# A change to a kernel

A Trainium2 kernel in raw Bass. Each change is traced through the code before it is run; then its result is given, and at the end why.

## The inputs

From the reference program:

~~~python
kernel_name = 'mk_adaln_ffn_d2_seqx_r8_5d3135'
~~~

The reference program's inputs, by name, type and shape:

~~~text
x: float32 [128, 32, 512]
cond_128: float32 [128, 128]
fside_S_0: float32 [32]
L0_cond_W0: float32 [128, 128]
L0_cond_b0: float32 [128]
L0_cond_W1: float32 [128, 128]
L0_cond_b1: float32 [128]
L0_cond_W2: float32 [128, 8]
L0_cond_b2: float32 [8]
L0_cond_weight: float32 [8, 32, 32, 1]
L0_cond_bias_k: float32 [8, 32]
L0_ffn_W_base: float32 [512, 512]
L0_ffn_b_base: float32 [512]
L0_ffn_enc0: float32 [32, 512]
L0_ffn_enc1: float32 [8, 512]
L0_ffn_coefs0: float32 [3, 512, 32]
L0_ffn_coefs1: float32 [3, 512, 8]
L0_ffn_mask0: bool [3, 512, 32]
L0_ffn_mask1: bool [3, 512, 8]
L1_cond_weight: float32 [32, 8, 9]
L1_cond_c_weight: float32 [32, 128]
L1_ffn_w1: float32 [1376, 512]
L1_ffn_w2: float32 [512, 1376]
L1_ffn_w3: float32 [1376, 512]
~~~

## The kernel

This version passes the check below. Parts that the changes do not touch are left out, as marked.

~~~python
import concourse.bass as bass
from concourse import mybir
from contextlib import ExitStack
FP32 = mybir.dt.float32
BF16 = mybir.dt.bfloat16
ALU = mybir.AluOpType
ACT = mybir.ActivationFunctionType
AX = mybir.AxisListType
P = 128
BATCH, CH, H = 128, 32, 512
PH = 4
Q = H // PH
TB = P // CH
TILES = BATCH // TB
KATT = 8
EXPERTS = 3
RANK = 40
GROUPS, TAPS = 4, 9
GC = CH // GROUPS
SLOTS = TAPS + 2 * (PH - 1)
HID = 1376
HK = (HID + P - 1) // P
HL = HID - (HK - 1) * P
CHUNKS = [(0, 464), (464, 464), (928, 448)]
NC = len(CHUNKS)
CW = 464
EGROUPS = [(0, 4), (4, 8), (8, HK)]
COND_OPS = 3 * P + KATT + CH + 2
COND_ROWS = H + CH + KATT
EPS = 1e-5
MAGIC = 12582912.0
U1, U2 = 4, 2
STAGE0 = 21
def build(nc, x, cond_ops, cond_rows, expert_ops, wbT, enc, coefs, masks, fT, convw, fw1, fw3, fw2, out):
    ctx = ExitStack()
    with ctx:
        def sb(name, shape, dt):
            return ctx.enter_context(nc.sbuf_tensor(name, shape, dt))
        def sem(name):
            return ctx.enter_context(nc.semaphore(name))
# ... lines 41 to 44 left out
        step = sb("step", [P, TILES], FP32)
        ident = sb("ident", [P, P], FP32)
        identb = sb("identb", [P, P], BF16)
        wsum = sb("wsum", [P, 3, 2], FP32)
        wtot = sb("wtot", [P, 3, 2], FP32)
        wmean = sb("wmean", [P, 3], FP32)
        whalf = sb("whalf", [P, 2, 3], FP32)
        REGION = 10240
        region = sb("region", [P, REGION], FP32)
        used = [0]
        def cut(n):
            used[0] += n
            assert used[0] <= REGION, used[0]
            return region[:, used[0] - n:used[0]]
        mixw = cut(TILES * P).rearrange("p (t c) -> p t c", t=TILES)
        rows6 = cut(TILES * P // 2).bitcast(BF16)
        weff = cut(PH * H).rearrange("p (r n) -> p r n", r=PH)
        xs = cut(U1 * H).rearrange("p (s r q) -> p s r q", s=U1, r=PH)
        used1 = used[0]
        used[0] = 0
        gate = cut(2 * HID).rearrange("p (s n) -> p s n", s=2)
        g = cut(2 * HID).rearrange("p (s n) -> p s n", s=2)
        gmag = cut(HID)
        gq = cut(HID).bitcast(BF16).rearrange("p (s n) -> p s n", s=2)
        hT = cut(HK * P).bitcast(BF16).rearrange("p (s k c) -> p s k c", s=2, k=HK)
        used[0] = used1
        yT = [sb(f"yT{s}", [P, PH, P], FP32) for s in range(2)]
        x1p = [sb(f"x1p{s}", [P, TB, Q + 2], FP32) for s in range(2)]
        toep = sb("toep", [P, SLOTS, CH], FP32)
        zmax = sb("zmax", [P, P], FP32)
        mraw = sb("mraw", [P, 1], FP32)
        step1 = sb("step1", [P, 1], FP32)
        scale = sb("scale", [P, 2], FP32)
        srep = sb("srep", [P, P], FP32)
        zs = sb("zs", [P, PH, P], FP32)
        neg = sb("neg", [P, HID], BF16)
        ft_sb = x1_all[:, 0:4, :]
        wb_sb = x1_all[:, 4:8, :]
        cf_sb = x1_all[:, 9, 0:EXPERTS * PH * RANK].rearrange("p (e n) -> p e n", e=EXPERTS)
        mcf = x1_all[:, 8, 0:EXPERTS * PH * RANK].rearrange("p (e n) -> p e n", e=EXPERTS)
        cfs = x1_all[:, 10, 0:2 * PH * RANK].rearrange("p (a n) -> p a n", a=2)
        mk_sb = x1_all[:, 15, H // 2:H // 2 + EXPERTS * PH * RANK // 4].bitcast(mybir.dt.uint8).rearrange("p (e n) -> p e n", e=EXPERTS)
# ... lines 87 to 99 left out
        ones1 = x1_all[0:1, 13, 384:512]
        cr_sb = x1_all[0:1, 17:19, :].rearrange("p a n -> p (a n)")[:, 0:COND_ROWS]
        bb_sb, fs_sb, b2_sb = cr_sb[:, 0:H], cr_sb[:, H:H + CH], cr_sb[:, H + CH:COND_ROWS]
        enc_sb = x1_all[0:RANK, 14, :]
        g_sb = x1_all[0:RANK, 11, :]
# ... lines 105 to 111 left out
        bbr = x1_all[0:1, 19:20, :]
        bbs = x1_all[0:1, 20, :].bitcast(BF16)[:, 0:H]
        bbs2 = x1_all[0:1, 20, :].bitcast(BF16)[:, H:2 * H]
        bbs3 = x1_all[0:1, 15, :].bitcast(BF16)
        bb3 = sb("bb3", [P, H], BF16)
        sel = sb("sel", [P, 2, P], BF16)
        stage = x1_all[:, STAGE0:TILES, :].rearrange("p t n -> p (t n)")[:, 0:PH * HID]
        stage2 = x1_all[:, STAGE0:TILES, :].rearrange("p t n -> p (t n)")[:, 0:HK * H]
        ps = ctx.enter_context(nc.psum_tensor("ps", [P, 8, 512], FP32))
        gT = ps[:, 4:7, 0:4 * P // 2].bitcast(BF16)
        ld_cond = sem("ld_cond")
        ld_fold = sem("ld_fold")
        ld_wb = sem("ld_wb")
        ld_rows1 = sem("ld_rows1")
        ld_exp = sem("ld_exp")
        ld_conv = sem("ld_conv")
        ld_rows = sem("ld_rows")
        zeroed = sem("zeroed")
        dve0 = sem("dve0")
        h1_mm, h1_act, h2_mm, h2_act = sem("h1_mm"), sem("h1_act"), sem("h2_mm"), sem("h2_act")
        ctx_mm, logit_mm, exp_act = sem("ctx_mm"), sem("logit_mm"), sem("exp_act")
        attT_mm, aggb_mm, aggw_mm = sem("attT_mm"), sem("aggb_mm"), sem("aggw_mm")
        nmax_done, att_done, attT_done, cb_done = sem("nmax_done"), sem("att_done"), sem("attT_done"), sem("cb_done")
        bb_done, cfs_done, g_mm, g_ev = sem("bb_done"), sem("cfs_done"), sem("g_mm"), sem("g_ev")
        weff_mm, weff_ev, mix_ev, ctx_ev = sem("weff_mm"), sem("weff_ev"), sem("mix_ev"), sem("ctx_ev")
        ld_w = sem("ld_w")
        w_abs = sem("w_abs")
        pool0 = sem("pool0")
# ... lines 140 to 142 left out
        w_free = sem("w_free")
        x_loaded = [sem(f"x_loaded{s}") for s in range(U1)]
        shuffled = [sem(f"shuffled{s}") for s in range(2)]
        yT_mm, yT_ev = sem("yT_mm"), sem("yT_ev")
        x1_mm, x1_done = sem("x1_mm"), sem("x1_done")
        z_mm, zmax_done, zmaxT_mm = sem("z_mm"), sem("zmax_done"), sem("zmaxT_mm")
        mraw_done, step_done, scale_done = sem("mraw_done"), sem("step_done"), sem("scale_done")
        srep_mm, srep_done, zs_done, zq_done = sem("srep_mm"), sem("srep_done"), sem("zs_done"), sem("zq_done")
        steps_kept = sem("steps_kept")
        gpart_done = sem("gpart_done")
        deq_done, rowdeq_done = sem("deq_done"), sem("rowdeq_done")
        up_mm, gate_done, g_done = sem("up_mm"), sem("gate_done"), sem("g_done")
        gmax_done, gstep_done, gscale_done, gdeq_done = sem("gmax_done"), sem("gstep_done"), sem("gscale_done"), sem("gdeq_done")
        gmag_done, gq_done, hT_mm, hT_done = sem("gmag_done"), sem("gq_done"), sem("hT_mm"), sem("hT_done")
        down_mm, y_done, stored = sem("down_mm"), sem("y_done"), sem("stored")
        deq = sb("deq", [P, TILES, 2], FP32)
        rowdeq = sb("rowdeq", [P, 2, 2], FP32)
        gmax = sb("gmax", [P, NC], FP32)
        gst = sb("gst", [P, 2, 4], FP32)
        def weight_parts(w):
# ... lines 163 to 167 left out
            return parts + [(HL, stage2[0:HL, (HK - 1) * H:HK * H], down_q[0:HL, HK - 1, :], H)]
        def mix_copy(copy, oq, j):
            src = ps[CH * oq:CH * oq + CH, 0:2, :].rearrange("p k n -> p (k n)").rearrange(
                "p (g t j) -> p g t j", t=TILES, j=TB)[:, :, :, j]
            dst = mixw[CH * j:CH * j + CH, :, j * CH + oq:(j + 1) * CH:4].rearrange("p t g -> p g t")
            return copy(dst, src)
        block = ctx.enter_context(nc.Block())
        @block.sync
        def _(sp):
            sp.dma_start(co_sb, cond_ops).then_inc(ld_cond, 16)
            sp.dma_start(cr_sb, cond_rows).then_inc(ld_rows1, 16)
            sp.dma_start(eo_sb, expert_ops).then_inc(ld_exp, 16)
            for t in range(U1):
                sp.dma_start(xs[:, t], x[t]).then_inc(x_loaded[t], 16)
            sp.wait_ge(zeroed, 1)
            sp.wait_ge(bb_done, 1)
            for k, part in enumerate((bbs, bbs2, bbs3[:, 0:H])):
                sp.dma_start(bb3[k:k + 1, :], part).then_inc(ld_rows, 16)
            sp.wait_ge(cb_done, 1)
            for a in range(2):
                for k in range(3):
                    sp.dma_start(rows6[3 * a + k:3 * a + k + 1, :].rearrange("p (b o) -> p b o", b=BATCH),
                                 cbs[:, k, a, :]).then_inc(ld_rows, 16)
            def shuffle(k, u):
                d = 2 + u
                s, tile = d % 2, 4 * k + d
                sp.wait_ge(x1_done, tile + 1)
                for b in range(TB):
                    sp.dma_start(x1p[s][:, b, 1:Q + 1],
                                 x1_all[b * CH:(b + 1) * CH, tile, :]).then_inc(shuffled[s], 16)
                if not (isinstance(k, int) and tile + U1 >= TILES):
                    sp.dma_start(xs[:, d % U1], x[tile + U1]).then_inc(x_loaded[d % U1], 16)
# ... lines 200 to 206 left out
            with sp.Fori(0, TILES) as t:
                sp.wait_ge(y_done, t + 1)
                sp.dma_start(out[t], x1_all[:, t, :]).then_inc(stored, 16)
            sp.wait_ge(stored, 16 * TILES)
        @block.gpsimd
        def _(pool):
            n = [0]
            def link(ins):
                n[0] += 1
                ins.then_inc(pool0, 1)
                pool.wait_ge(pool0, n[0])
            nc.gpsimd.memset(bb3[:], 0.0)
            link(nc.gpsimd.memset(rows6, 0.0))
            nc.gpsimd.memset(ones1, 1.0)
            nc.gpsimd.memset(sel[:], 0.0).then_inc(pool0, 1)
            n[0] += 1
            nc.gpsimd.memset(ident[:], 0.0).then_inc(pool0, 1)
            n[0] += 1
            pool.wait_ge(pool0, n[0])
            nc.gpsimd.memset(sel[0:3, 0, :], 1.0)
            link(nc.gpsimd.memset(sel[0:6, 1, :], 1.0))
            nc.gpsimd.memset(sel[0:3, 1, :], 0.0)
            link(nc.gpsimd.affine_select(out=ident[:], in_=ident[:], compare_op=ALU.not_equal, fill=1.0,
                                         base=0, pattern=[[-1, P]], channel_multiplier=1))
            link(nc.gpsimd.memset(toep[:], 0.0))
            link(nc.gpsimd.tensor_copy(identb[:], ident[:]))
            nc.gpsimd.memset(mixw, 0.0)
            nc.gpsimd.memset(x1p[0][:], 0.0)
            nc.gpsimd.memset(x1p[1][:], 0.0)
            link(nc.gpsimd.memset(wsum[:], 0.0))
            nc.gpsimd.nop().then_inc(zeroed, 1)
            above = 0
            for w in range(3):
                pool.wait_ge(w_abs, 2 * (w + 1))
                link(nc.gpsimd.partition_all_reduce(wtot[:, w, :], wsum[:, w, :], P, bass.bass_isa.ReduceOp.add))
                link(nc.gpsimd.tensor_tensor(wmean[:, w:w + 1], wtot[:, w, 0:1], wtot[:, w, 1:2], ALU.add))
# ... lines 243 to 254 left out
        def _(act):
            def weight_load(w):
                src = (fw1, fw3, fw2)[w]
                if w < 2:
                    for r in range(PH):
                        act.dma_start(stage[:, r * HID:(r + 1) * HID], src[:, r, :]).then_inc(ld_w, 16)
                else:
                    full = (HK - 1) * P
                    act.dma_start(stage2[:, 0:(HK - 1) * H].rearrange("p (k n) -> p k n", n=H),
                                  src[0:full, :].rearrange("(k p) n -> p k n", p=P)).then_inc(ld_w, 16)
                    act.dma_start(stage2[0:HL, (HK - 1) * H:HK * H], src[full:HID, :]).then_inc(ld_w, 16)
            def weight_sum(w):
                if w < 2:
                    act.wait_ge(ld_w, 16 * PH * (w + 1))
                    nc.scalar.activation(up_q[w][:].rearrange("p r n -> p (r n)"), stage, ACT.Abs,
                                         accum_out=wsum[:, w, 0:1]).then_inc(w_abs, 2)
                else:
                    act.wait_ge(ld_w, 16 * (2 * PH + 2))
                    nc.scalar.activation(down_q[:, 0:HK - 1, :].rearrange("p k n -> p (k n)"),
                                         stage2[:, 0:(HK - 1) * H], ACT.Abs, accum_out=wsum[:, 2, 0:1]).then_inc(w_abs, 1)
                    nc.scalar.activation(down_q[0:HL, HK - 1, :], stage2[0:HL, (HK - 1) * H:HK * H], ACT.Abs,
                                         accum_out=wsum[0:HL, 2, 1:2]).then_inc(w_abs, 1)
            def weight_signs(w):
                act.wait_ge(w_half, w + 1)
                for rows, src, dst, width in weight_parts(w):
                    nc.scalar.activation(dst, src, ACT.Sign, bias=whalf[0:rows, 1, w:w + 1]).then_inc(w_sign, 1)
                    signs[0] += 1
                    act.wait_ge(w_sign, signs[0])
                    nc.scalar.activation(dst, dst, ACT.Relu).then_inc(w_above, 1)
            signs = [0]
            act.dma_start(cf_sb, coefs).then_inc(ld_fold, 16)
            act.dma_start(mk_sb, masks).then_inc(ld_fold, 16)
            act.dma_start(ft_sb, fT).then_inc(ld_fold, 16)
            act.dma_start(enc_sb, enc).then_inc(ld_fold, 16)
            act.dma_start(wb_sb, wbT).then_inc(ld_wb, 16)
            weight_load(0)
            act.wait_ge(ld_cond, 16)
            act.wait_ge(h1_mm, 1)
            nc.scalar.activation(h1_sb, ps[:, 6, 0:BATCH], ACT.Gelu, bias=b0_sb).then_inc(h1_act, 1)
            act.wait_ge(h2_mm, 1)
            nc.scalar.activation(h2_sb, ps[:, 6, 128:256], ACT.Gelu, bias=b1_sb).then_inc(h2_act, 1)
            act.wait_ge(zeroed, 1)
            for r in range(PH):
                for gr in range(GROUPS):
                    p0 = gr * GC * PH + r
                    act.dma_start(toep[p0:p0 + (GC - 1) * PH + 1:PH, PH - 1 + r:PH - 1 + r + TAPS, gr * GC:(gr + 1) * GC],
                                  convw[gr]).then_inc(ld_conv, 16)
            act.wait_ge(nmax_done, 1)
            nc.scalar.activation(e_sb, ps[:, 7, 0:KATT], ACT.Exp, bias=nmax, accum_out=esum).then_inc(exp_act, 1)
            act.wait_ge(aggw_mm, 1)
            for oq in (2, 3):
                for j in range(TB):
                    mix_copy(nc.scalar.copy, oq, j).then_inc(mix_ev, 1)
            weight_sum(0)
            for w in range(3):
                weight_signs(w)
                if w < 2:
                    act.wait_ge(w_free, w + 1)
                    weight_load(w + 1)
                    weight_sum(w + 1)
            def silu(k, u, c):
                t = 2 * k + u
                c0, width = CHUNKS[c]
                bank = 2 * ((NC * u + c) % 2)
                act.wait_ge(up_mm, NC * t + c + 1)
                if c == 0:
                    act.wait_ge(rowdeq_done, t + 1)
# ... lines 322 to 335 left out
            def act_step(k, u, first=False):
                silu(k, u, 0)
                silu(k, u, 1)
                if not first:
                    evacuate(*((k, 0) if u else (k - 1, 1)))
                silu(k, u, 2)
# ... lines 342 to 348 left out
        def _(dve):
            n = [0]
            def link(ins):
                n[0] += 1
                ins.then_inc(dve0, 1)
                dve.wait_ge(dve0, n[0])
            V = nc.vector
            dve.wait_ge(ld_rows1, 16)
            link(V.tensor_copy(bbs, bb_sb))
            link(V.tensor_tensor(bbr[:, 0, :], bb_sb, bbs, ALU.subtract))
            link(V.tensor_copy(bbs2, bbr[:, 0, :]))
            link(V.tensor_tensor(bbr[:, 0, :], bbr[:, 0, :], bbs2, ALU.subtract))
            V.tensor_copy(bbs3[:, 0:H], bbr[:, 0, :]).then_inc(bb_done, 1)
            dve.wait_ge(ld_fold, 64)
            link(V.tensor_tensor(mcf, cf_sb, mk_sb, ALU.mult))
            link(V.tensor_tensor(cfs[:, 1, :], mcf[:, 0, :], mcf[:, 1, :], ALU.add))
            V.tensor_tensor(cfs[:, 0, :], cfs[:, 1, :], mcf[:, 2, :], ALU.add).then_inc(cfs_done, 1)
            dve.wait_ge(logit_mm, 1)
            V.tensor_reduce(nmax, ps[:, 7, 0:KATT], AX.X, ALU.max, negate=True).then_inc(nmax_done, 1)
            dve.wait_ge(g_mm, 1)
            V.tensor_copy(g_sb, ps[0:RANK, 4, :]).then_inc(g_ev, 1)
            dve.wait_ge(exp_act, 1)
            link(V.reciprocal(einv, esum))
            V.tensor_scalar(att, e_sb, einv, None, ALU.mult).then_inc(att_done, 1)
            dve.wait_ge(attT_mm, 1)
            V.tensor_copy(attT, ps[0:KATT, 7, 128:256]).then_inc(attT_done, 1)
            dve.wait_ge(ld_wb, 16)
            for r in range(PH):
                dve.wait_ge(weff_mm, r + 1)
                V.tensor_tensor(weff[:, r, :], ps[:, r, :], wb_sb[:, r, :], ALU.add).then_inc(weff_ev, 1)
            dve.wait_ge(aggb_mm, 1)
            link(V.tensor_copy(cbv, ps[:, 5, 0:2 * CH]))
            v = cbv.rearrange("p (a n) -> p a n", a=2)
            link(V.tensor_copy(cbs[:, 0], v))
            link(V.tensor_tensor(cbr[:, :, 0:CH], v, cbs[:, 0], ALU.subtract))
            link(V.tensor_copy(cbs[:, 1], cbr[:, :, 0:CH]))
            link(V.tensor_tensor(cbr[:, :, CH:2 * CH], cbr[:, :, 0:CH], cbs[:, 1], ALU.subtract))
            V.tensor_copy(cbs[:, 2], cbr[:, :, CH:2 * CH]).then_inc(cb_done, 1)
            dve.wait_ge(zeroed, 1)
            dve.wait_ge(aggw_mm, 1)
            for oq in (0, 1):
                for j in range(TB):
                    mix_copy(V.tensor_copy, oq, j).then_inc(mix_ev, 1)
            dve.wait_ge(ld_rows, 16 * 9)
            def absmax_z(k, d):
                t = 4 * k + d
                dve.wait_ge(z_mm, t + 1)
                V.tensor_reduce(zmax[:].rearrange("p (b c) -> p b c", b=TB),
                                ps[:, 4 + d % 2, :].rearrange("p (b r c) -> p b c r", b=TB, r=PH),
                                AX.X, ALU.max, apply_absolute_value=True).then_inc(zmax_done, 1)
            def row_scale(k, d):
                t = 4 * k + d
                dve.wait_ge(zmaxT_mm, t + 1)
                V.tensor_reduce(mraw[:], ps[:, 6 + d % 2, 0:P], AX.X, ALU.max).then_inc(mraw_done, 1)
                dve.wait_ge(mraw_done, t + 1)
                V.tensor_scalar(step1[:], mraw[:], EPS, 1.0 / 127.0, ALU.max, ALU.mult).then_inc(step_done, 1)
                dve.wait_ge(step_done, t + 1)
                V.reciprocal(scale[:, d % 2:d % 2 + 1], step1[:]).then_inc(scale_done, 1)
                V.tensor_copy(step[:, bass.ds(t, 1)], step1[:]).then_inc(steps_kept, 1)
            def add_residual(k, d):
                t = 4 * k + d
                dve.wait_ge(x1_mm, t + 1)
                V.tensor_tensor(x1_all[:, t, :], ps[:, 2 + d % 2, :],
                                xs[:, d % U1].rearrange("p r q -> p (r q)"), ALU.add).then_inc(x1_done, 1)
            def evac_y(k, d):
                t = 4 * k + d
                dve.wait_ge(yT_mm, t + 1)
                V.tensor_copy(yT[d % 2][:].rearrange("p r c -> p (r c)"), ps[:, d % 2, :]).then_inc(yT_ev, 1)
            def quantise_z(k, d):
                t = 4 * k + d
                dve.wait_ge(srep_mm, t + 1)
                V.tensor_copy(srep[:], ps[:, 6 + d % 2, 128:256]).then_inc(srep_done, 1)
                dve.wait_ge(srep_done, t + 1)
                V.tensor_tensor(zs[:].rearrange("p r (b c) -> p b r c", b=TB),
                                ps[:, 4 + d % 2, :].rearrange("p (b r c) -> p b r c", b=TB, r=PH),
                                srep[:].rearrange("p (b one c) -> p b one c", b=TB, one=1).to_broadcast([P, TB, PH, CH]),
                                ALU.mult).then_inc(zs_done, 1)
                dve.wait_ge(zs_done, t + 1)
                V.tensor_scalar(zq_all[:, t].rearrange("p r c -> p (r c)"), zs[:].rearrange("p r c -> p (r c)"),
                                MAGIC, MAGIC, ALU.add, ALU.subtract).then_inc(zq_done, 1)
            def dve_step(k, d, b=True, a=True, q=True):
                if q:
                    absmax_z(k, d - 2)
                    row_scale(k, d - 2)
                if b:
                    add_residual(k, d)
                if a:
                    evac_y(k, d + 1)
                if q:
                    quantise_z(k, d - 2)
            evac_y(0, 0)
            dve_step(0, 0, q=False)
            dve_step(0, 1, q=False)
            with dve.Fori(0, 4) as k:
# ... lines 443 to 448 left out
            dve_step(7, 2)
            dve_step(7, 3, a=False)
            dve_step(7, 4, b=False, a=False)
            dve_step(7, 5, b=False, a=False)
            dve.wait_ge(steps_kept, TILES)
            V.tensor_scalar(deq[:, :, 0], step[:], wmean[:, 0:1], None, ALU.mult).then_inc(deq_done, 1)
            V.tensor_scalar(deq[:, :, 1], step[:], wmean[:, 1:2], None, ALU.mult).then_inc(deq_done, 1)
            dve.wait_ge(deq_done, 2)
            def row_factors(k, u):
                t = 2 * k + u
                V.tensor_copy(rowdeq[:, u, :], deq[:, t, :]).then_inc(rowdeq_done, 1)
            def gated(k, u, c):
                t = 2 * k + u
                c0, width = CHUNKS[c]
                bank = 2 * ((NC * u + c) % 2) + 1
                if c == 0:
                    dve.wait_ge(rowdeq_done, t + 1)
                dve.wait_ge(gate_done, NC * t + c + 1)
                if c == 0 and not (isinstance(k, int) and t < 2):
                    dve.wait_ge(gq_done, t - 1)
                V.scalar_tensor_tensor(g[:, u, c0:c0 + width], ps[:, bank, 0:width], rowdeq[:, u, 1:2],
                                       gate[:, u, c0:c0 + width], ALU.mult, ALU.mult).then_inc(g_done, 1)
                dve.wait_ge(g_done, NC * t + c + 1)
                V.tensor_reduce(gmax[:, c:c + 1], g[:, u, c0:c0 + width], AX.X, ALU.max,
                                apply_absolute_value=True).then_inc(gpart_done, 1)
            def quantise_g(k, u):
                t = 2 * k + u
                dve.wait_ge(gpart_done, NC * (t + 1))
                V.tensor_reduce(gst[:, u, 0:1], gmax[:], AX.X, ALU.max).then_inc(gmax_done, 1)
                dve.wait_ge(gmax_done, t + 1)
                V.tensor_scalar(gst[:, u, 1:2], gst[:, u, 0:1], EPS, 1.0 / 127.0, ALU.max, ALU.mult).then_inc(gstep_done, 1)
                dve.wait_ge(gstep_done, t + 1)
                V.reciprocal(gst[:, u, 2:3], gst[:, u, 1:2]).then_inc(gscale_done, 1)
                dve.wait_ge(gscale_done, t + 1)
                if not (isinstance(k, int) and t < 2):
                    dve.wait_ge(hT_mm, NC * (t - 1))
                V.tensor_scalar(gmag, g[:, u, :], gst[:, u, 2:3], MAGIC, ALU.mult, ALU.add).then_inc(gmag_done, 1)
                dve.wait_ge(gmag_done, t + 1)
                V.tensor_scalar(gq[:, u, :], gmag, MAGIC, None, ALU.subtract).then_inc(gq_done, 1)
                V.tensor_scalar(gst[:, u, 3:4], gst[:, u, 1:2], wmean[:, 2:3], None, ALU.mult).then_inc(gdeq_done, 1)
            def finish(k, u):
                t = 2 * k + u
                dve.wait_ge(down_mm, t + 1)
                dve.wait_ge(gdeq_done, t + 1)
                V.scalar_tensor_tensor(x1_all[:, t, :], ps[:, 7, :], gst[:, u, 3:4], x1_all[:, t, :],
                                       ALU.mult, ALU.add).then_inc(y_done, 1)
            def dve_step2(k, u, first=False, last=False):
                for c in range(NC):
                    gated(k, u, c)
                if not last:
                    row_factors(*((k + 1, 0) if u else (k, 1)))
                quantise_g(k, u)
                if not first:
                    finish(*((k, 0) if u else (k - 1, 1)))
            row_factors(0, 0)
            dve_step2(0, 0, first=True)
            dve_step2(0, 1)
            with dve.Fori(1, TILES // 2 - 1) as k:
                dve_step2(k, 0)
# ... lines 508 to 512 left out
        def _(pe):
            mm = nc.tensor.matmul
            pe.wait_ge(ld_cond, 16)
            mm(ps[:, 6, 0:BATCH], w0_sb, cond_sb, start=True, stop=True).then_inc(h1_mm, 1)
            pe.wait_ge(zeroed, 1)
            pe.wait_ge(ld_rows1, 16)
            mm(ps[:, 5, CH:2 * CH], cond_sb, cw_sb, start=True, stop=False)
            mm(ps[:, 5, CH:2 * CH], ones1, fs_sb, start=False, stop=True).then_inc(ctx_mm, 1)
            pe.wait_ge(h1_act, 1)
            mm(ps[:, 6, 128:256], w1c_sb, h1_sb, start=True, stop=True).then_inc(h2_mm, 1)
            pe.wait_ge(cfs_done, 1)
            pe.wait_ge(ld_fold, 64)
            for c in range(PH):
                last = mm(ps[0:RANK, 4, :], cfs[:, 0, c * RANK:(c + 1) * RANK], ft_sb[:, c, :],
                          start=(c == 0), stop=(c == PH - 1))
            last.then_inc(g_mm, 1)
            pe.wait_ge(h2_act, 1)
            mm(ps[:, 7, 0:KATT], h2_sb, w2c_sb, start=True, stop=False)
            mm(ps[:, 7, 0:KATT], ones1, b2_sb, start=False, stop=True).then_inc(logit_mm, 1)
            pe.wait_ge(g_ev, 1)
            for r in range(PH):
                mm(ps[:, r, :], enc_sb[:, r * Q:(r + 1) * Q], g_sb, start=True, stop=True).then_inc(weff_mm, 1)
            pe.wait_ge(att_done, 1)
            nc.tensor.transpose(ps[0:KATT, 7, 128:256], att, ident[:]).then_inc(attT_mm, 1)
            pe.wait_ge(attT_done, 1)
            pe.wait_ge(ld_exp, 16)
            mm(ps[:, 5, 0:CH], attT, bk_sb, start=True, stop=True).then_inc(aggb_mm, 1)
            pe.wait_ge(weff_ev, 2)
            for o4 in range(CH // 4):
                last = mm(ps[:, o4 // 4, (o4 % 4) * BATCH:(o4 % 4 + 1) * BATCH],
                          kw_sb[:, o4 * P:(o4 + 1) * P], attT, start=True, stop=True)
            last.then_inc(aggw_mm, 1)
            pe.wait_ge(mix_ev, 16)
            pe.wait_ge(ld_rows, 16 * 9)
            pe.wait_ge(ld_conv, 16 * PH * GROUPS)
            def mix(k, d):
                t = 4 * k + d
                o = ps[:, d % 2, :]
                pe.wait_ge(x_loaded[d % U1], 16 * (k + d // U1 + 1))
                if not (isinstance(k, int) and t < 2):
                    pe.wait_ge(yT_ev, t - 1)
                rows = rows6[:, bass.ds(t * P, P)].rearrange("p (one c) -> p one c", one=1).to_broadcast([P, PH, P])
                mm(o, sel[:, 0, :], rows, start=True, stop=False)
                for r in range(PH):
                    last = mm(o[:, r * P:(r + 1) * P], xs[:, d % U1, r, :], mixw[:, t, :],
                              start=False, stop=(r == PH - 1))
                last.then_inc(yT_mm, 1)
            def ffn0(k, d):
                t = 4 * k + d
                o = ps[:, 2 + d % 2, :]
                pe.wait_ge(yT_ev, t + 1)
                if not (isinstance(k, int) and t < 2):
                    pe.wait_ge(x1_done, t - 1)
                mm(o, sel[:, 0, :], bb3[:], start=True, stop=False)
                for r in range(PH):
                    last = mm(o, yT[d % 2][:, r, :], weff[:, r, :], start=False, stop=(r == PH - 1))
                last.then_inc(x1_mm, 1)
            def conv(k, d):
                t = 4 * k + d
                o = ps[:, 4 + d % 2, :]
                pe.wait_ge(shuffled[d % 2], 16 * TB * (2 * k + d // 2 + 1))
                rows = rows6[:, bass.ds(t * P, P)].rearrange("p (b one c) -> p b one c", b=TB, one=1)\
                    .to_broadcast([P, TB, PH, CH])
                mm(o, sel[:, 1, :], rows, start=True, stop=False)
                for b in range(TB):
                    for dq in (-1, 0, 1):
                        s0 = 2 * PH - 1 - PH * dq
                        last = mm(o[:, b * P:(b + 1) * P], x1p[d % 2][:, b, 1 + dq:1 + dq + Q],
                                  toep[:, s0:s0 + PH, :].rearrange("p r c -> p (r c)"),
                                  start=False, stop=(b == TB - 1 and dq == 1))
                last.then_inc(z_mm, 1)
            def transpose_max(k, d):
                t = 4 * k + d
                pe.wait_ge(zmax_done, t + 1)
                nc.tensor.transpose(ps[:, 6 + d % 2, 0:P], zmax[:], ident[:]).then_inc(zmaxT_mm, 1)
            def spread_scale(k, d):
                t = 4 * k + d
                pe.wait_ge(scale_done, t + 1)
                nc.tensor.transpose(ps[:, 6 + d % 2, 128:256], scale[:, d % 2:d % 2 + 1].to_broadcast([P, P]),
                                    ident[:]).then_inc(srep_mm, 1)
            def pe_step(k, d, b=True, a=True, c=True, q=True):
                if b:
                    ffn0(k, d)
                if q:
                    transpose_max(k, d - 2)
                if a:
                    mix(k, d + 1)
                if q:
                    spread_scale(k, d - 2)
                if c:
                    conv(k, d - 1)
            mix(0, 0)
            pe_step(0, 0, c=False, q=False)
            pe_step(0, 1, q=False)
            with pe.Fori(0, 7) as k:
                for u in range(U1):
                    pe_step(k, u + 2)
            pe_step(7, 2)
            pe_step(7, 3, a=False)
            pe_step(7, 4, b=False, a=False)
            pe_step(7, 5, b=False, a=False, c=False)
            pe.wait_ge(zq_done, TILES)
            pe.wait_ge(w_free, 3)
            def up(k, u, c):
                t = 2 * k + u
                c0, width = CHUNKS[c]
                bank = 2 * ((NC * u + c) % 2)
                if not (isinstance(k, int) and NC * t + c < 2):
                    pe.wait_ge(g_done, NC * t + c - 1)
                for r in range(PH):
                    for half in range(2):
                        last = mm(ps[:, bank + half, 0:width], zq_all[:, t, r, :],
                                  up_q[half][:, r, c0:c0 + width], start=(r == 0), stop=(r == PH - 1))
                last.then_inc(up_mm, 1)
            def transpose_g(k, u):
                t = 2 * k + u
                pe.wait_ge(gq_done, t + 1)
                for e, (k0, k1) in enumerate(EGROUPS):
                    if not (isinstance(k, int) and t < 1):
                        pe.wait_ge(hT_done, NC * (t - 1) + e + 1)
                    for c in range(k0, k1):
                        w = P if c < HK - 1 else HL
                        last = nc.tensor.transpose(gT[0:w, e, (c - k0) * P:(c - k0 + 1) * P], gq[:, u, c * P:c * P + w], identb[:])
                    last.then_inc(hT_mm, 1)
            def down(k, u):
                t = 2 * k + u
                if not (isinstance(k, int) and t < 1):
                    pe.wait_ge(y_done, t)
                for e, (k0, k1) in enumerate(EGROUPS):
                    pe.wait_ge(hT_done, NC * t + e + 1)
                    for c in range(k0, k1):
                        w = P if c < HK - 1 else HL
                        last = mm(ps[:, 7, :], hT[0:w, u, c, :], down_q[0:w, c, :],
                                  start=(c == 0), stop=(c == HK - 1))
                last.then_inc(down_mm, 1)
            def pe_step2(k, u, first=False):
                before = (k, 0) if u else (k - 1, 1)
                up(k, u, 0)
                up(k, u, 1)
                if not first:
                    transpose_g(*before)
                up(k, u, 2)
                if not first:
                    down(*before)
            pe_step2(0, 0, first=True)
            pe_step2(0, 1)
            with pe.Fori(1, TILES // 2) as k:
                pe_step2(k, 0)
# ... lines 661 to 674 left out
def kernel(**inputs):
# ... lines 676 to 679 left out
    def phase(m):
        return m.reshape(m.shape[:-1] + (Q, PH)).swapaxes(-1, -2).reshape(m.shape)
    def chunked(m):
        return m.reshape(-1, P, m.shape[-1]).transpose(1, 0, 2)
    def per_expert(c0, c1):
        c = np.concatenate([c0, c1], axis=-1)
        return c.reshape(EXPERTS, PH, P, RANK).transpose(2, 0, 1, 3).reshape(P, EXPERTS, PH * RANK)
# ... lines 687 to 704 left out
    for name, m in arrays.items():
        feeds["in_" + name] = np.ascontiguousarray(m)
        args.append(nc.dram_tensor("in_" + name, m.shape, mybir.dt.from_np(m.dtype), kind="ExternalInput").ap())
    args.append(nc.dram_tensor("out", (TILES, P, H), FP32, kind="ExternalOutput").ap())
# ... lines 709 to 713 left out
~~~

## The check

Each version is built for the chip and then run in the instruction-level simulator with its race detector on. The run must end, and the outputs must be finite and agree with the reference within bounds. A version can fail by a data race, a semaphore race, a deadlock, NaN or inf, wrong values, a read of memory that it has not written, or a refusal by the build. The simulator fills memory that was never written with NaN and refuses most reads of bytes that still belong to an earlier tile. The race detector takes semaphore waits and drains, with what follows from them, as order. Queue order serves between TensorE's matmuls and transposes, except in the row-tile case below; on another engine it does not order a compute instruction's write after an earlier compute instruction's read, whatever the distance. It also counts as data races, when nothing orders them, two engines on one PSUM bank and 32-partition quadrant, reads included; two matmuls from different row tiles of one tiling mode into one bank and quadrant; and two Pool instructions in which different Q7 cores both read or both write the same 16 partitions, the cores being counted from each operand's start partition. A wait on an engine's compute instruction covers its earlier compute instructions. Most reads of SBUF or PSUM bytes last written under another tensor's name are refused, padding included.

## Change 1, to the kernel above

~~~diff
--- before.py
+++ after.py
@@ -3,6 +3,7 @@
 from contextlib import ExitStack
 FP32 = mybir.dt.float32
 BF16 = mybir.dt.bfloat16
+FP32R = mybir.dt.float32r
 ALU = mybir.AluOpType
 ACT = mybir.ActivationFunctionType
 AX = mybir.AxisListType
@@ -29,7 +30,8 @@
 COND_ROWS = H + CH + KATT
 EPS = 1e-5
 MAGIC = 12582912.0
-U1, U2 = 4, 2
+U1 = 4
+WEFF_BANKS = (2, 3, 6, 4)
 STAGE0 = 21
 def build(nc, x, cond_ops, cond_rows, expert_ops, wbT, enc, coefs, masks, fT, convw, fw1, fw3, fw2, out):
     ctx = ExitStack()
@@ -49,7 +51,7 @@
         wtot = sb("wtot", [P, 3, 2], FP32)
         wmean = sb("wmean", [P, 3], FP32)
         whalf = sb("whalf", [P, 2, 3], FP32)
-        REGION = 10240
+        REGION = 9664
         region = sb("region", [P, REGION], FP32)
         used = [0]
         def cut(n):
@@ -57,27 +59,25 @@
             assert used[0] <= REGION, used[0]
             return region[:, used[0] - n:used[0]]
         mixw = cut(TILES * P).rearrange("p (t c) -> p t c", t=TILES)
+        neg = cut(HID // 2).bitcast(BF16)
+        xs = cut(U1 * H).rearrange("p (s r q) -> p s r q", s=U1, r=PH)
         rows6 = cut(TILES * P // 2).bitcast(BF16)
-        weff = cut(PH * H).rearrange("p (r n) -> p r n", r=PH)
-        xs = cut(U1 * H).rearrange("p (s r q) -> p s r q", s=U1, r=PH)
-        used1 = used[0]
+        toep = cut(SLOTS * CH).rearrange("p (s c) -> p s c", s=SLOTS)
         used[0] = 0
         gate = cut(2 * HID).rearrange("p (s n) -> p s n", s=2)
         g = cut(2 * HID).rearrange("p (s n) -> p s n", s=2)
         gmag = cut(HID)
         gq = cut(HID).bitcast(BF16).rearrange("p (s n) -> p s n", s=2)
         hT = cut(HK * P).bitcast(BF16).rearrange("p (s k c) -> p s k c", s=2, k=HK)
-        used[0] = used1
-        yT = [sb(f"yT{s}", [P, PH, P], FP32) for s in range(2)]
+        weff = [sb(f"weff{n}", [P, PH, H], FP32R) for n in range(2)]
+        yT = [[sb(f"yT{s}_{n}", [P, PH, P], FP32R) for n in range(2)] for s in range(2)]
         x1p = [sb(f"x1p{s}", [P, TB, Q + 2], FP32) for s in range(2)]
-        toep = sb("toep", [P, SLOTS, CH], FP32)
         zmax = sb("zmax", [P, P], FP32)
         mraw = sb("mraw", [P, 1], FP32)
         step1 = sb("step1", [P, 1], FP32)
         scale = sb("scale", [P, 2], FP32)
         srep = sb("srep", [P, P], FP32)
         zs = sb("zs", [P, PH, P], FP32)
-        neg = sb("neg", [P, HID], BF16)
         ft_sb = x1_all[:, 0:4, :]
         wb_sb = x1_all[:, 4:8, :]
         cf_sb = x1_all[:, 9, 0:EXPERTS * PH * RANK].rearrange("p (e n) -> p e n", e=EXPERTS)
@@ -120,12 +120,14 @@
         ps = ctx.enter_context(nc.psum_tensor("ps", [P, 8, 512], FP32))
         gT = ps[:, 4:7, 0:4 * P // 2].bitcast(BF16)
         ld_cond = sem("ld_cond")
+        ld_coef = sem("ld_coef")
         ld_fold = sem("ld_fold")
         ld_wb = sem("ld_wb")
         ld_rows1 = sem("ld_rows1")
         ld_exp = sem("ld_exp")
         ld_conv = sem("ld_conv")
         ld_rows = sem("ld_rows")
+        consts = sem("consts")
         zeroed = sem("zeroed")
         dve0 = sem("dve0")
         h1_mm, h1_act, h2_mm, h2_act = sem("h1_mm"), sem("h1_act"), sem("h2_mm"), sem("h2_act")
@@ -133,6 +135,7 @@
         attT_mm, aggb_mm, aggw_mm = sem("attT_mm"), sem("aggb_mm"), sem("aggw_mm")
         nmax_done, att_done, attT_done, cb_done = sem("nmax_done"), sem("att_done"), sem("attT_done"), sem("cb_done")
         bb_done, cfs_done, g_mm, g_ev = sem("bb_done"), sem("cfs_done"), sem("g_mm"), sem("g_ev")
+        weff_sum, weff_high = sem("weff_sum"), sem("weff_high")
         weff_mm, weff_ev, mix_ev, ctx_ev = sem("weff_mm"), sem("weff_ev"), sem("mix_ev"), sem("ctx_ev")
         ld_w = sem("ld_w")
         w_abs = sem("w_abs")
@@ -143,19 +146,20 @@
         w_free = sem("w_free")
         x_loaded = [sem(f"x_loaded{s}") for s in range(U1)]
         shuffled = [sem(f"shuffled{s}") for s in range(2)]
+        yhigh_done = sem("yhigh_done")
         yT_mm, yT_ev = sem("yT_mm"), sem("yT_ev")
         x1_mm, x1_done = sem("x1_mm"), sem("x1_done")
         z_mm, zmax_done, zmaxT_mm = sem("z_mm"), sem("zmax_done"), sem("zmaxT_mm")
+        mixw_zeroed = sem("mixw_zeroed")
         mraw_done, step_done, scale_done = sem("mraw_done"), sem("step_done"), sem("scale_done")
         srep_mm, srep_done, zs_done, zq_done = sem("srep_mm"), sem("srep_done"), sem("zs_done"), sem("zq_done")
         steps_kept = sem("steps_kept")
         gpart_done = sem("gpart_done")
-        deq_done, rowdeq_done = sem("deq_done"), sem("rowdeq_done")
+        rowdeq_done = sem("rowdeq_done")
         up_mm, gate_done, g_done = sem("up_mm"), sem("gate_done"), sem("g_done")
         gmax_done, gstep_done, gscale_done, gdeq_done = sem("gmax_done"), sem("gstep_done"), sem("gscale_done"), sem("gdeq_done")
         gmag_done, gq_done, hT_mm, hT_done = sem("gmag_done"), sem("gq_done"), sem("hT_mm"), sem("hT_done")
         down_mm, y_done, stored = sem("down_mm"), sem("y_done"), sem("stored")
-        deq = sb("deq", [P, TILES, 2], FP32)
         rowdeq = sb("rowdeq", [P, 2, 2], FP32)
         gmax = sb("gmax", [P, NC], FP32)
         gst = sb("gst", [P, 2, 4], FP32)
@@ -177,9 +181,20 @@
             sp.dma_start(co_sb, cond_ops).then_inc(ld_cond, 16)
             sp.dma_start(cr_sb, cond_rows).then_inc(ld_rows1, 16)
             sp.dma_start(eo_sb, expert_ops).then_inc(ld_exp, 16)
-            for t in range(U1):
+            sp.dma_start(cf_sb, coefs).then_inc(ld_coef, 16)
+            sp.dma_start(mk_sb, masks).then_inc(ld_coef, 16)
+            sp.dma_start(xs[:, 0], x[0]).then_inc(x_loaded[0], 16)
+            sp.dma_start(ft_sb, fT).then_inc(ld_fold, 16)
+            sp.dma_start(enc_sb, enc).then_inc(ld_fold, 16)
+            sp.dma_start(wb_sb, wbT).then_inc(ld_wb, 16)
+            for t in range(1, U1):
                 sp.dma_start(xs[:, t], x[t]).then_inc(x_loaded[t], 16)
             sp.wait_ge(zeroed, 1)
+            for r in range(PH):
+                for gr in range(GROUPS):
+                    p0 = gr * GC * PH + r
+                    sp.dma_start(toep[p0:p0 + (GC - 1) * PH + 1:PH, PH - 1 + r:PH - 1 + r + TAPS, gr * GC:(gr + 1) * GC],
+                                 convw[gr]).then_inc(ld_conv, 16)
             sp.wait_ge(bb_done, 1)
             for k, part in enumerate((bbs, bbs2, bbs3[:, 0:H])):
                 sp.dma_start(bb3[k:k + 1, :], part).then_inc(ld_rows, 16)
@@ -215,22 +230,19 @@
                 n[0] += 1
                 ins.then_inc(pool0, 1)
                 pool.wait_ge(pool0, n[0])
+            nc.gpsimd.memset(ones1, 1.0)
+            link(nc.gpsimd.memset(ident[:], 0.0))
+            link(nc.gpsimd.affine_select(out=ident[:], in_=ident[:], compare_op=ALU.not_equal, fill=1.0,
+                                         base=0, pattern=[[-1, P]], channel_multiplier=1))
+            nc.gpsimd.nop().then_inc(consts, 1)
             nc.gpsimd.memset(bb3[:], 0.0)
-            link(nc.gpsimd.memset(rows6, 0.0))
-            nc.gpsimd.memset(ones1, 1.0)
-            nc.gpsimd.memset(sel[:], 0.0).then_inc(pool0, 1)
-            n[0] += 1
-            nc.gpsimd.memset(ident[:], 0.0).then_inc(pool0, 1)
-            n[0] += 1
-            pool.wait_ge(pool0, n[0])
+            nc.gpsimd.memset(rows6.bitcast(FP32), 0.0)
+            nc.gpsimd.memset(toep, 0.0)
+            link(nc.gpsimd.memset(sel[:], 0.0))
             nc.gpsimd.memset(sel[0:3, 0, :], 1.0)
             link(nc.gpsimd.memset(sel[0:6, 1, :], 1.0))
             nc.gpsimd.memset(sel[0:3, 1, :], 0.0)
-            link(nc.gpsimd.affine_select(out=ident[:], in_=ident[:], compare_op=ALU.not_equal, fill=1.0,
-                                         base=0, pattern=[[-1, P]], channel_multiplier=1))
-            link(nc.gpsimd.memset(toep[:], 0.0))
-            link(nc.gpsimd.tensor_copy(identb[:], ident[:]))
-            nc.gpsimd.memset(mixw, 0.0)
+            nc.gpsimd.tensor_copy(identb[:], ident[:])
             nc.gpsimd.memset(x1p[0][:], 0.0)
             nc.gpsimd.memset(x1p[1][:], 0.0)
             link(nc.gpsimd.memset(wsum[:], 0.0))
@@ -282,29 +294,23 @@
                     act.wait_ge(w_sign, signs[0])
                     nc.scalar.activation(dst, dst, ACT.Relu).then_inc(w_above, 1)
             signs = [0]
-            act.dma_start(cf_sb, coefs).then_inc(ld_fold, 16)
-            act.dma_start(mk_sb, masks).then_inc(ld_fold, 16)
-            act.dma_start(ft_sb, fT).then_inc(ld_fold, 16)
-            act.dma_start(enc_sb, enc).then_inc(ld_fold, 16)
-            act.dma_start(wb_sb, wbT).then_inc(ld_wb, 16)
-            weight_load(0)
             act.wait_ge(ld_cond, 16)
             act.wait_ge(h1_mm, 1)
             nc.scalar.activation(h1_sb, ps[:, 6, 0:BATCH], ACT.Gelu, bias=b0_sb).then_inc(h1_act, 1)
             act.wait_ge(h2_mm, 1)
             nc.scalar.activation(h2_sb, ps[:, 6, 128:256], ACT.Gelu, bias=b1_sb).then_inc(h2_act, 1)
-            act.wait_ge(zeroed, 1)
-            for r in range(PH):
-                for gr in range(GROUPS):
-                    p0 = gr * GC * PH + r
-                    act.dma_start(toep[p0:p0 + (GC - 1) * PH + 1:PH, PH - 1 + r:PH - 1 + r + TAPS, gr * GC:(gr + 1) * GC],
-                                  convw[gr]).then_inc(ld_conv, 16)
             act.wait_ge(nmax_done, 1)
             nc.scalar.activation(e_sb, ps[:, 7, 0:KATT], ACT.Exp, bias=nmax, accum_out=esum).then_inc(exp_act, 1)
+            weight_load(0)
+            act.wait_ge(mixw_zeroed, 1)
             act.wait_ge(aggw_mm, 1)
             for oq in (2, 3):
                 for j in range(TB):
                     mix_copy(nc.scalar.copy, oq, j).then_inc(mix_ev, 1)
+            for r in range(PH):
+                act.wait_ge(weff_sum, r + 1)
+                nc.scalar.copy(weff[0][:, r, :], wb_sb[:, r, :]).then_inc(weff_high, 1)
+            act.wait_ge(zeroed, 1)
             weight_sum(0)
             for w in range(3):
                 weight_signs(w)
@@ -353,29 +359,25 @@
                 ins.then_inc(dve0, 1)
                 dve.wait_ge(dve0, n[0])
             V = nc.vector
-            dve.wait_ge(ld_rows1, 16)
-            link(V.tensor_copy(bbs, bb_sb))
-            link(V.tensor_tensor(bbr[:, 0, :], bb_sb, bbs, ALU.subtract))
-            link(V.tensor_copy(bbs2, bbr[:, 0, :]))
-            link(V.tensor_tensor(bbr[:, 0, :], bbr[:, 0, :], bbs2, ALU.subtract))
-            V.tensor_copy(bbs3[:, 0:H], bbr[:, 0, :]).then_inc(bb_done, 1)
-            dve.wait_ge(ld_fold, 64)
+            def evac_y(k, d):
+                t = 4 * k + d
+                high, low = (yT[d % 2][n][:].rearrange("p r c -> p (r c)") for n in range(2))
+                dve.wait_ge(yT_mm, t + 1)
+                V.tensor_copy(high, ps[:, d % 2, :]).then_inc(yhigh_done, 1)
+                dve.wait_ge(yhigh_done, t + 1)
+                V.tensor_tensor(low, ps[:, d % 2, :], high.bitcast(FP32), ALU.subtract).then_inc(yT_ev, 1)
+            V.memset(mixw, 0.0).then_inc(mixw_zeroed, 1)
+            dve.wait_ge(ld_coef, 32)
             link(V.tensor_tensor(mcf, cf_sb, mk_sb, ALU.mult))
             link(V.tensor_tensor(cfs[:, 1, :], mcf[:, 0, :], mcf[:, 1, :], ALU.add))
             V.tensor_tensor(cfs[:, 0, :], cfs[:, 1, :], mcf[:, 2, :], ALU.add).then_inc(cfs_done, 1)
             dve.wait_ge(logit_mm, 1)
             V.tensor_reduce(nmax, ps[:, 7, 0:KATT], AX.X, ALU.max, negate=True).then_inc(nmax_done, 1)
-            dve.wait_ge(g_mm, 1)
-            V.tensor_copy(g_sb, ps[0:RANK, 4, :]).then_inc(g_ev, 1)
             dve.wait_ge(exp_act, 1)
             link(V.reciprocal(einv, esum))
             V.tensor_scalar(att, e_sb, einv, None, ALU.mult).then_inc(att_done, 1)
             dve.wait_ge(attT_mm, 1)
             V.tensor_copy(attT, ps[0:KATT, 7, 128:256]).then_inc(attT_done, 1)
-            dve.wait_ge(ld_wb, 16)
-            for r in range(PH):
-                dve.wait_ge(weff_mm, r + 1)
-                V.tensor_tensor(weff[:, r, :], ps[:, r, :], wb_sb[:, r, :], ALU.add).then_inc(weff_ev, 1)
             dve.wait_ge(aggb_mm, 1)
             link(V.tensor_copy(cbv, ps[:, 5, 0:2 * CH]))
             v = cbv.rearrange("p (a n) -> p a n", a=2)
@@ -384,11 +386,28 @@
             link(V.tensor_copy(cbs[:, 1], cbr[:, :, 0:CH]))
             link(V.tensor_tensor(cbr[:, :, CH:2 * CH], cbr[:, :, 0:CH], cbs[:, 1], ALU.subtract))
             V.tensor_copy(cbs[:, 2], cbr[:, :, CH:2 * CH]).then_inc(cb_done, 1)
-            dve.wait_ge(zeroed, 1)
+            dve.wait_ge(mixw_zeroed, 1)
             dve.wait_ge(aggw_mm, 1)
             for oq in (0, 1):
                 for j in range(TB):
                     mix_copy(V.tensor_copy, oq, j).then_inc(mix_ev, 1)
+            dve.wait_ge(ld_rows1, 16)
+            link(V.tensor_copy(bbs, bb_sb))
+            link(V.tensor_tensor(bbr[:, 0, :], bb_sb, bbs, ALU.subtract))
+            link(V.tensor_copy(bbs2, bbr[:, 0, :]))
+            link(V.tensor_tensor(bbr[:, 0, :], bbr[:, 0, :], bbs2, ALU.subtract))
+            V.tensor_copy(bbs3[:, 0:H], bbr[:, 0, :]).then_inc(bb_done, 1)
+            dve.wait_ge(g_mm, 1)
+            V.tensor_copy(g_sb, ps[0:RANK, 4, :]).then_inc(g_ev, 1)
+            dve.wait_ge(ld_wb, 16)
+            for r in range(PH):
+                dve.wait_ge(weff_mm, r + 1)
+                V.tensor_tensor(wb_sb[:, r, :], ps[:, WEFF_BANKS[r], :], wb_sb[:, r, :], ALU.add).then_inc(weff_sum, 1)
+            evac_y(0, 0)
+            for r in range(PH):
+                dve.wait_ge(weff_high, r + 1)
+                V.tensor_tensor(weff[1][:, r, :], wb_sb[:, r, :], weff[0][:, r, :].bitcast(FP32),
+                                ALU.subtract).then_inc(weff_ev, 1)
             dve.wait_ge(ld_rows, 16 * 9)
             def absmax_z(k, d):
                 t = 4 * k + d
@@ -410,10 +429,6 @@
                 dve.wait_ge(x1_mm, t + 1)
                 V.tensor_tensor(x1_all[:, t, :], ps[:, 2 + d % 2, :],
                                 xs[:, d % U1].rearrange("p r q -> p (r q)"), ALU.add).then_inc(x1_done, 1)
-            def evac_y(k, d):
-                t = 4 * k + d
-                dve.wait_ge(yT_mm, t + 1)
-                V.tensor_copy(yT[d % 2][:].rearrange("p r c -> p (r c)"), ps[:, d % 2, :]).then_inc(yT_ev, 1)
             def quantise_z(k, d):
                 t = 4 * k + d
                 dve.wait_ge(srep_mm, t + 1)
@@ -436,7 +451,6 @@
                     evac_y(k, d + 1)
                 if q:
                     quantise_z(k, d - 2)
-            evac_y(0, 0)
             dve_step(0, 0, q=False)
             dve_step(0, 1, q=False)
             with dve.Fori(0, 4) as k:
@@ -449,14 +463,10 @@
             dve_step(7, 2)
             dve_step(7, 3, a=False)
             dve_step(7, 4, b=False, a=False)
-            dve_step(7, 5, b=False, a=False)
-            dve.wait_ge(steps_kept, TILES)
-            V.tensor_scalar(deq[:, :, 0], step[:], wmean[:, 0:1], None, ALU.mult).then_inc(deq_done, 1)
-            V.tensor_scalar(deq[:, :, 1], step[:], wmean[:, 1:2], None, ALU.mult).then_inc(deq_done, 1)
-            dve.wait_ge(deq_done, 2)
             def row_factors(k, u):
                 t = 2 * k + u
-                V.tensor_copy(rowdeq[:, u, :], deq[:, t, :]).then_inc(rowdeq_done, 1)
+                V.tensor_scalar(rowdeq[:, u, :], wmean[:, 0:2], step[:, bass.ds(t, 1)], None,
+                                ALU.mult).then_inc(rowdeq_done, 1)
             def gated(k, u, c):
                 t = 2 * k + u
                 c0, width = CHUNKS[c]
@@ -500,7 +510,10 @@
                 quantise_g(k, u)
                 if not first:
                     finish(*((k, 0) if u else (k - 1, 1)))
+            dve.wait_ge(steps_kept, TILES - 1)
             row_factors(0, 0)
+            dve_step(7, 5, b=False, a=False)
+            dve.wait_ge(steps_kept, TILES)
             dve_step2(0, 0, first=True)
             dve_step2(0, 1)
             with dve.Fori(1, TILES // 2 - 1) as k:
@@ -514,37 +527,35 @@
             mm = nc.tensor.matmul
             pe.wait_ge(ld_cond, 16)
             mm(ps[:, 6, 0:BATCH], w0_sb, cond_sb, start=True, stop=True).then_inc(h1_mm, 1)
-            pe.wait_ge(zeroed, 1)
+            pe.wait_ge(consts, 1)
             pe.wait_ge(ld_rows1, 16)
             mm(ps[:, 5, CH:2 * CH], cond_sb, cw_sb, start=True, stop=False)
             mm(ps[:, 5, CH:2 * CH], ones1, fs_sb, start=False, stop=True).then_inc(ctx_mm, 1)
             pe.wait_ge(h1_act, 1)
             mm(ps[:, 6, 128:256], w1c_sb, h1_sb, start=True, stop=True).then_inc(h2_mm, 1)
-            pe.wait_ge(cfs_done, 1)
-            pe.wait_ge(ld_fold, 64)
-            for c in range(PH):
-                last = mm(ps[0:RANK, 4, :], cfs[:, 0, c * RANK:(c + 1) * RANK], ft_sb[:, c, :],
-                          start=(c == 0), stop=(c == PH - 1))
-            last.then_inc(g_mm, 1)
             pe.wait_ge(h2_act, 1)
             mm(ps[:, 7, 0:KATT], h2_sb, w2c_sb, start=True, stop=False)
             mm(ps[:, 7, 0:KATT], ones1, b2_sb, start=False, stop=True).then_inc(logit_mm, 1)
-            pe.wait_ge(g_ev, 1)
-            for r in range(PH):
-                mm(ps[:, r, :], enc_sb[:, r * Q:(r + 1) * Q], g_sb, start=True, stop=True).then_inc(weff_mm, 1)
             pe.wait_ge(att_done, 1)
             nc.tensor.transpose(ps[0:KATT, 7, 128:256], att, ident[:]).then_inc(attT_mm, 1)
             pe.wait_ge(attT_done, 1)
             pe.wait_ge(ld_exp, 16)
             mm(ps[:, 5, 0:CH], attT, bk_sb, start=True, stop=True).then_inc(aggb_mm, 1)
-            pe.wait_ge(weff_ev, 2)
             for o4 in range(CH // 4):
                 last = mm(ps[:, o4 // 4, (o4 % 4) * BATCH:(o4 % 4 + 1) * BATCH],
                           kw_sb[:, o4 * P:(o4 + 1) * P], attT, start=True, stop=True)
             last.then_inc(aggw_mm, 1)
+            pe.wait_ge(cfs_done, 1)
+            pe.wait_ge(ld_fold, 32)
+            for c in range(PH):
+                last = mm(ps[0:RANK, 4, :], cfs[:, 0, c * RANK:(c + 1) * RANK], ft_sb[:, c, :],
+                          start=(c == 0), stop=(c == PH - 1))
+            last.then_inc(g_mm, 1)
+            pe.wait_ge(g_ev, 1)
+            for r in range(PH):
+                mm(ps[:, WEFF_BANKS[r], :], enc_sb[:, r * Q:(r + 1) * Q], g_sb, start=True, stop=True).then_inc(weff_mm, 1)
             pe.wait_ge(mix_ev, 16)
             pe.wait_ge(ld_rows, 16 * 9)
-            pe.wait_ge(ld_conv, 16 * PH * GROUPS)
             def mix(k, d):
                 t = 4 * k + d
                 o = ps[:, d % 2, :]
@@ -565,7 +576,9 @@
                     pe.wait_ge(x1_done, t - 1)
                 mm(o, sel[:, 0, :], bb3[:], start=True, stop=False)
                 for r in range(PH):
-                    last = mm(o, yT[d % 2][:, r, :], weff[:, r, :], start=False, stop=(r == PH - 1))
+                    for n, (yn, wn) in enumerate(((0, 0), (0, 1), (1, 0))):
+                        last = mm(o, yT[d % 2][yn][:, r, :], weff[wn][:, r, :],
+                                  start=False, stop=(r == PH - 1 and n == 2))
                 last.then_inc(x1_mm, 1)
             def conv(k, d):
                 t = 4 * k + d
@@ -602,7 +615,9 @@
                 if c:
                     conv(k, d - 1)
             mix(0, 0)
+            pe.wait_ge(weff_ev, PH)
             pe_step(0, 0, c=False, q=False)
+            pe.wait_ge(ld_conv, 16 * PH * GROUPS)
             pe_step(0, 1, q=False)
             with pe.Fori(0, 7) as k:
                 for u in range(U1):
@@ -610,8 +625,7 @@
             pe_step(7, 2)
             pe_step(7, 3, a=False)
             pe_step(7, 4, b=False, a=False)
-            pe_step(7, 5, b=False, a=False, c=False)
-            pe.wait_ge(zq_done, TILES)
+            pe.wait_ge(zq_done, TILES - 1)
             pe.wait_ge(w_free, 3)
             def up(k, u, c):
                 t = 2 * k + u
@@ -645,16 +659,19 @@
                         last = mm(ps[:, 7, :], hT[0:w, u, c, :], down_q[0:w, c, :],
                                   start=(c == 0), stop=(c == HK - 1))
                 last.then_inc(down_mm, 1)
-            def pe_step2(k, u, first=False):
+            def pe_step2(k, u):
                 before = (k, 0) if u else (k - 1, 1)
                 up(k, u, 0)
                 up(k, u, 1)
-                if not first:
-                    transpose_g(*before)
+                transpose_g(*before)
                 up(k, u, 2)
-                if not first:
-                    down(*before)
-            pe_step2(0, 0, first=True)
+                down(*before)
+            up(0, 0, 0)
+            transpose_max(7, 3)
+            up(0, 0, 1)
+            spread_scale(7, 3)
+            up(0, 0, 2)
+            pe.wait_ge(zq_done, TILES)
             pe_step2(0, 1)
             with pe.Fori(1, TILES // 2) as k:
                 pe_step2(k, 0)
~~~

### Trace

1. The hunks, in order.
- `FP32R` is added; `U2` goes; `WEFF_BANKS = (2, 3, 6, 4)`.
- `REGION` becomes 9664. `neg` and `toep` move into it; `weff` becomes two FP32R tensors outside; `yT` becomes four FP32R tensors.
- Semaphores `ld_coef`, `consts`, `weff_sum`, `weff_high`, `yhigh_done`, `mixw_zeroed` are added; `deq` and `deq_done` go.
- SP takes the coef, mask, fT, enc, wb and toep loads.
- Pool: constants first, then `consts`; the mixw memset goes, and several links merge.
- ACT: `weight_load(0)` is later; weff high copies are added.
- DVE: mixw memset, split `evac_y`, reordered prologue, `row_factors` from `wmean` and `step`, last z tile after `row_factors(0, 0)`.
- PE: g and weff follow aggw; three products in `ffn0`; tile 31's transposes sit between the first `up` calls.

2. Region arithmetic. Phase one: mixw [0,4096), neg [4096,4784), xs [4784,6832), rows6 [6832,8880), toep [8880,9360). Phase two: gate [0,2752), g to 5504, gmag to 6880, gq to 8256, hT to 9664. Both asserts hold, the second exactly.

3. SBUF total. x1_all 65536, zq_all as bf16 32768, up_q 22016 and down_q 11264 (their declarations are left out; sizes taken from use), region 38656, weff 16384, yT 8192, x1p 4160, zs 2048, bb3 1024, zmax, srep, ident and sel 512 each, identb 256, small ones about 300. The sum is about 204640 bytes. The Trainium skill's SBUF page gives about 208 KiB usable, 212992 bytes, so roughly 8 KB remain.

4. Pool. `ident` memset is linked before `affine_select`, itself linked before the `consts` nop, so `ones1` and `ident` are complete for PE. `sel` zero is linked before the ones; `sel[0:6, 1, :]` is linked before `sel[0:3, 1, :]`. `identb` reads `ident` after its link. All these operands start at partition 0, so the Q7 core assignment agrees. The link on `wsum` covers the unlinked ones before `zeroed`.

5. Does PE read `sel`, `bb3` or `rows6` without a wait on `zeroed`? `mix(0, 0)` follows `pe.wait_ge(ld_rows, 16 * 9)`. All nine DMAs are issued after SP's `wait_ge(zeroed, 1)`, so the memsets precede. `toep` is read first by `conv(0, 0)` in `pe_step(0, 1)`, behind `ld_conv` 256; its 16 DMAs also follow `zeroed`.

6. mixw. DVE zeroes it; DVE and ACT both wait for `mixw_zeroed`, then copy quadrants 0,1 and 2,3. PE waits for `mix_ev` 16. Closed.

7. Loads. `ld_coef` 32 is two DMAs, `ld_fold` 32 is fT and enc, `ld_wb` 16 is one. Each wait asks for the full total, so no partial count is trusted.

8. Prologue progress. PE: h1, ctx, h2, logits, att, aggb, aggw, g, weff, mix. DVE: cfs, nmax, einv, att, attT, cbs, mix copies, bbs, g_sb, weff sums, evac_y(0,0), lows. ACT: h1, h2, exp, mix copies, highs. PE's g needs `cfs_done`, first in DVE's list. `mix(0, 0)` needs `mix_ev` 16 and `ld_rows` 144; SP gets `cb_done` and `bb_done` from DVE before DVE waits on `yT_mm`. No cycle appears.

9. Prologue banks. g writes bank 4 while copies read banks 0 and 1. Weff writes 2, 3, 6, 4: bank 6 was last read by ACT for h2, covered by `h2_act`; bank 4 by DVE, covered by `g_ev`. `mix(0, 0)` writes bank 0 after `mix_ev` 16, while DVE may still read banks 6 or 4. `ffn0(0, 0)` writes bank 2 only after `weff_ev` 4, which follows all four sums. Disjoint throughout.

10. Weff split. DVE adds into `wb_sb` (`weff_sum`), ACT writes `weff[0]` after that wait (`weff_high`), DVE subtracts after its own wait. RAW on `wb_sb` within DVE goes through ACT. x1_all tiles 4 to 7 are overwritten later by `add_residual`, after `x1_mm`, hence after `weff_ev` and all reads.

11. yT split. `high` is written, `yhigh_done` t+1 waited, `low` written with `yT_ev`. Tile 0: 1 and 1; tile 17: 18; tile 31: 32. `mix` of tile t+2 waits `yT_ev` t+1, incremented by the second read of the bank. Overwriting `yT[d % 2]` at tile t+1 follows `x1_mm` t, which covers `ffn0` of t-1. Both matmul operands are FP32R, and DVE reads through a FP32 bitcast. Products high·high, high·low and low·high omit only low·low, a second-order term, provided that a FP32R write rounds; the Trainium skill does not say. `stop` falls on r=3, n=2.

12. Could the phase join stall? DVE waits `steps_kept` 31, given by `row_scale(7, 2)`, then runs `row_factors(0, 0)`, then tile 31. PE waits `zq_done` 31, also met, and runs `up(0,0,0)`, `transpose_max(7,3)`, `up(0,0,1)`, `spread_scale(7,3)`. The first two ups have no `g_done` wait. `up(0,0,2)` waits `g_done` 1, from `gated(0,0,0)`, which follows DVE's tile 31; both transposes for that tile are already issued. `silu(0,0,0)` has up_mm 1 and rowdeq_done 1. No cycle.

13. Join banks. Up uses 0,1 then 2,3. Banks 0,1 were last read under `yT_ev`, 2,3 under `x1_done` 32, reached through the shuffle and `conv(7, 3)`. Tile 31 uses banks 5 and 7. `transpose_g(0,0)` takes 4 to 6 and `down` 7, both after `pe.wait_ge(zq_done, TILES)`. Third up reuses 0,1 after `g_done` 1, which follows ACT's `gate_done` 1.

14. Join memory. gate overwrites mixw after `up_mm` 1, which covers PE's mixes. g overwrites mixw, neg and the start of xs: DVE's xs reads precede `x1_done` 32, then SP, PE, ACT and `gate_done`. So this WAR does not rest on queue order. neg's use is left out; PE's `w_free` 3 stands before every up. gmag, gq and hT overwrite xs, rows6 and toep, all last read by PE before `up_mm` 1 or under the same `x1_done` chain.

15. `row_factors` multiplies `wmean[:, 0:2]` by the step column. This equals the removed `deq` values. Column 0 is covered by 31; the others by 32. `wmean` was already read with no printed DVE wait; the loop lines between are left out, and the new read stays after them. A register-offset column as a pointer scalar is one [P, 1] operand; no printed rule forbids it. rowdeq reuse: `gate_done` and `g_done` waits of the preceding chunks cover both readers.

16. Hidden x1_all aliases (cbs, cbr, attT) could meet the moved g_sb; the lines are left out and are not guessed. Printed tiles 8, 9, 10, 11, 13, 14, 15 (columns 0 to 255 against 256 to 375), 17 to 20 do not overlap.

17. Weighing. No fault is established. The riskiest new access is DVE's write of `g` over xs with tile 31 moved into the second phase; `dve.wait_ge(gate_done, NC * t + c + 1)` closes it through the PE and SP chain. Residual doubt is FP32R rounding, the dynamic scalar operand and the hidden aliases. The forecast is that the run ends with matching values.

Verdict before the run: it passes the check (chance of passing: 82 in 100).

### Result

The version passed the check.

## Why change 1 passed

A near version failed with a data race:

~~~text
RaceCondition: Single-core race (core 0)
WRITE(wsum) without proper synchronization with prior op WRITE(wsum) which is Pool instruction #19, but this WRITE is only synchronized with Pool instructions through #8.
Prior Instruction I-341 :  PL Memset out=[dt.float32@wsum_set:[[6, 128], [1, 6]]] mode=Const constant=0  update:S[pool0]++1
Current Instruction I-485 : ACT Activation out=[dt.bfloat16@up_q0_set:[[5504, 128], [1, 5504]], dt.float32@wsum_set:[[6, 128], [1, 1]]] in=[dt.float32@x1_all_set+10752:[[16384, 128], [1, 5504]], 0, 1, 0] func=ActivationFunctionType.Abs  update:S[w_abs]+=2
~~~

From that version to this one:

~~~diff
--- before.py
+++ after.py
@@ -311,4 +311,5 @@
                 act.wait_ge(weff_sum, r + 1)
                 nc.scalar.copy(weff[0][:, r, :], wb_sb[:, r, :]).then_inc(weff_high, 1)
+            act.wait_ge(zeroed, 1)
             weight_sum(0)
             for w in range(3):
~~~

ACT's first `weight_sum(0)` writes `wsum[:, w, 0:1]` through `accum_out`, and Pool zeroes the same buffer with `link(nc.gpsimd.memset(wsum[:], 0.0))`. Before the change, ACT's `act.wait_ge(zeroed, 1)` stood ahead of its toep DMAs and so also ordered this pair. The change moves those DMAs to SP, and the wait stays with ACT as a line just before `weight_sum(0)`.

The near version lacks only that line. Its message names the pair: the Pool memset I-341 (Pool instruction #19) and the ACT Activation I-485. ACT was synchronized with Pool only through #8. ACT's other waits in the prologue, such as `h2_mm` and `aggw_mm`, lead back through PE to `consts`. That nop comes before the later memsets, so this is likely where the #8 comes from. `mixw_zeroed` comes from DVE and says nothing of Pool.

The deciding rule comes from the message and the stated check: two writes by different engines need semaphore order. The Trainium skill likewise says that engines run in parallel and synchronize only through semaphores. `zeroed` is raised after the linked wsum memset has completed, so the wait gives that order. On a chip, a late memset could erase the accumulated sum and corrupt `wmean`; not run.

The trace in hindsight. The forecast was right, but no step reached the access that the near version breaks. Step 1 lists ACT's later `weight_load(0)` and the added copies without the moved `act.wait_ge(zeroed, 1)`. Step 4 shows the wsum link before `zeroed`, yet never asks what orders ACT's `accum_out` after it. Step 5 follows the moved toep loads on SP and leaves out the wait that stood in front of them on ACT; step 7 counts only the other moved loads.

Recounting gives region ends of 9360 and 9664 and an SBUF sum near 204640 bytes.

The pass shows, for the simulator, that the FP32R products of step 11 agree within the bounds and that the pointer scalar at a register offset in step 15 and the hidden aliases of step 16 do no harm, all of which the trace left open. It does not by itself show that an FP32R write rounds. Step 3 took sizes from use, and steps 12 and 13 relied on the partly hidden `silu`.

To carry over. When DMAs move from one engine to another together with the wait in front of them, check what else on the old engine that wait ordered, here an `accum_out` write into a buffer that Pool zeroes.
